# Residual input taken from a ring of kept input tiles instead of a second load

A Trainium2 kernel in raw Bass, reviewed for correctness before it was run.

## The reference

~~~python
import numpy as np
import jax
import jax.numpy as jnp
def _softmax(x, axis=-1):
    return jax.nn.softmax(x, axis=axis)
def _gelu(x):
    return jax.nn.gelu(x, approximate=True)
def _silu(x):
    return jax.nn.silu(x)
def _sigmoid(x):
    return jax.nn.sigmoid(x)
def _layernorm(x, axis=-1, eps=1e-05):
    m = jnp.mean(x, axis=axis, keepdims=True)
    v = jnp.var(x, axis=axis, keepdims=True)
    return (x - m) / jnp.sqrt(v + eps)
def _scatter_add(tgt, idx, src, axis=0):
    return tgt.at[idx].add(src)
def _segment_sum(src, seg, n):
    return jax.ops.segment_sum(src, seg, n)
kernel_name = 'mk_seq_postln_d1_jaxref_r8_4a6538'
def setup_inputs(seed: int=0):
    np.random.seed(seed)
    _w = jnp.asarray
    def _L0_attn_setup():
        import jax, jax.numpy as jnp
        import numpy as np
        D_MODEL = 128
        NUM_HEADS = 16
        HEAD_DIM = D_MODEL // NUM_HEADS
        MAX_SEQ_LEN = 256
        def _rope_tables(seq_len, head_dim):
            inv_freq = 1.0 / 10000.0 ** (jnp.arange(0, head_dim, 2, dtype=jnp.float32) / head_dim)
            pos = jnp.arange(seq_len, dtype=jnp.float32)
            freqs = jnp.einsum('i,j->ij', pos, inv_freq)
            return (jnp.cos(freqs), jnp.sin(freqs))
        def _apply_rope(x, cos_half, sin_half):
            x_even = x[..., ::2]
            x_odd = x[..., 1::2]
            rot_even = x_even * cos_half - x_odd * sin_half
            rot_odd = x_even * sin_half + x_odd * cos_half
            return jnp.stack([rot_even, rot_odd], axis=-1).reshape(x.shape)
        key = jax.random.key(seed)
        ks = jax.random.split(key, 9)
        B, S = (2, 256)
        glorot = lambda k: jax.random.normal(k, (D_MODEL, D_MODEL), dtype=jnp.float32) * (1.0 / np.sqrt(D_MODEL))
        return {'x': jax.random.normal(ks[0], (B, S, D_MODEL), dtype=jnp.float32), 'wq': glorot(ks[1]), 'bq': jnp.zeros((D_MODEL,), jnp.float32), 'wk': glorot(ks[2]), 'bk': jnp.zeros((D_MODEL,), jnp.float32), 'wv': glorot(ks[3]), 'bv': jnp.zeros((D_MODEL,), jnp.float32), 'wo': glorot(ks[4]), 'bo': jnp.zeros((D_MODEL,), jnp.float32)}
    _L0_attn_in = _L0_attn_setup()
    def _L0_ffn_setup():
        import jax, jax.numpy as jnp
        import numpy as np
        H = 128
        E = 8
        B, S = (4, 256)
        key = jax.random.key(seed)
        k1, k2, k3, k4 = jax.random.split(key, 4)
        x = jax.random.normal(k1, (B, S, H), dtype=jnp.float32)
        wg = jax.random.normal(k2, (H, E), dtype=jnp.float32) * 0.02
        W = jax.random.normal(k3, (E, H, H), dtype=jnp.float32) * 0.02
        b = jax.random.normal(k4, (E, H), dtype=jnp.float32) * 0.02
        return {'x': x, 'wg': wg, 'W': W, 'b': b}
    _L0_ffn_in = _L0_ffn_setup()
    _d = {'L0_attn_x': _L0_attn_in['x'], 'L0_attn_wq': _L0_attn_in['wq'], 'L0_attn_bq': _L0_attn_in['bq'], 'L0_attn_wk': _L0_attn_in['wk'], 'L0_attn_bk': _L0_attn_in['bk'], 'L0_attn_wv': _L0_attn_in['wv'], 'L0_attn_bv': _L0_attn_in['bv'], 'L0_attn_wo': _L0_attn_in['wo'], 'L0_attn_bo': _L0_attn_in['bo'], 'L0_ffn_wg': _L0_ffn_in['wg'], 'L0_ffn_W': _L0_ffn_in['W'], 'L0_ffn_b': _L0_ffn_in['b']}
    _x0 = _d['L0_attn_x']
    _d['L0_attn_x'] = jax.random.normal(jax.random.fold_in(jax.random.key(seed), 1), (16, 256, 128), dtype=_x0.dtype)
    del _x0
    return _d
def reference(L0_attn_x, L0_attn_wq, L0_attn_bq, L0_attn_wk, L0_attn_bk, L0_attn_wv, L0_attn_bv, L0_attn_wo, L0_attn_bo, L0_ffn_wg, L0_ffn_W, L0_ffn_b):
    def _L0_attn_ref(x, wq, bq, wk, bk, wv, bv, wo, bo):
        import jax, jax.numpy as jnp
        import numpy as np
        D_MODEL = 128
        NUM_HEADS = 16
        HEAD_DIM = D_MODEL // NUM_HEADS
        MAX_SEQ_LEN = 256
        def _rope_tables(seq_len, head_dim):
            inv_freq = 1.0 / 10000.0 ** (jnp.arange(0, head_dim, 2, dtype=jnp.float32) / head_dim)
            pos = jnp.arange(seq_len, dtype=jnp.float32)
            freqs = jnp.einsum('i,j->ij', pos, inv_freq)
            return (jnp.cos(freqs), jnp.sin(freqs))
        def _apply_rope(x, cos_half, sin_half):
            x_even = x[..., ::2]
            x_odd = x[..., 1::2]
            rot_even = x_even * cos_half - x_odd * sin_half
            rot_odd = x_even * sin_half + x_odd * cos_half
            return jnp.stack([rot_even, rot_odd], axis=-1).reshape(x.shape)
        B, S, _ = x.shape
        q = (x @ wq + bq).reshape(B, S, NUM_HEADS, HEAD_DIM)
        k = (x @ wk + bk).reshape(B, S, NUM_HEADS, HEAD_DIM)
        v = (x @ wv + bv).reshape(B, S, NUM_HEADS, HEAD_DIM)
        cos, sin = _rope_tables(S, HEAD_DIM)
        cos = cos[None, :, None, :]
        sin = sin[None, :, None, :]
        q = _apply_rope(q, cos, sin)
        k = _apply_rope(k, cos, sin)
        q = q.transpose(0, 2, 1, 3)
        k = k.transpose(0, 2, 1, 3)
        v = v.transpose(0, 2, 1, 3)
        scores = jnp.einsum('bhqd,bhkd->bhqk', q, k) / jnp.sqrt(jnp.float32(HEAD_DIM))
        causal = jnp.where(jnp.tril(jnp.ones((S, S), jnp.float32)) == 0, -1000000000.0, 0.0)
        scores = scores + causal
        attn = jax.nn.softmax(scores, axis=-1)
        out = jnp.einsum('bhqk,bhkd->bhqd', attn, v)
        out = out.transpose(0, 2, 1, 3).reshape(B, S, D_MODEL)
        return out @ wo + bo
    def _L0_ffn_ref(x, wg, W, b):
        import jax, jax.numpy as jnp
        import numpy as np
        H = 128
        E = 8
        B, S = (4, 256)
        Bb, Ss, Hh = x.shape
        Ee = wg.shape[1]
        T = Bb * Ss
        C = T // Ee
        xt = x.reshape(T, Hh)
        logits = xt @ wg
        probs = jax.nn.softmax(logits, axis=-1)
        idx = jnp.argmax(probs, axis=-1)
        mask = jax.nn.one_hot(idx, Ee, dtype=xt.dtype)
        locations = jnp.cumsum(mask, axis=0) - mask
        mask = mask * (locations < C).astype(xt.dtype)
        gate = jnp.sum(probs * mask, axis=-1)
        loc_s = jnp.sum(locations * mask, axis=-1).astype(jnp.int32)
        loc_oh = jax.nn.one_hot(loc_s, C, dtype=xt.dtype)
        dispatch = mask[:, :, None] * loc_oh[:, None, :]
        combine = gate[:, None, None] * dispatch
        exp_in = jnp.einsum('tec,th->ech', dispatch, xt)
        exp_out = jnp.einsum('ech,efh->ecf', exp_in, W) + b[:, None, :]
        out = jnp.einsum('tec,ecf->tf', combine, exp_out)
        return out.reshape(Bb, Ss, Hh)
    x = L0_attn_x
    x = _layernorm(x + _L0_attn_ref(x, L0_attn_wq, L0_attn_bq, L0_attn_wk, L0_attn_bk, L0_attn_wv, L0_attn_bv, L0_attn_wo, L0_attn_bo), axis=-1)
    x = _layernorm(x + _L0_ffn_ref(x, L0_ffn_wg, L0_ffn_W, L0_ffn_b), axis=-1)
    return x
_drawn_inputs = setup_inputs
def setup_inputs(seed=0):
    import zlib
    import numpy as np
    out = dict(_drawn_inputs(seed))
    spreads = {'L0_attn_bq': (0.0, 0.456),
     'L0_attn_bk': (0.0, 0.573),
     'L0_attn_bv': (0.0, 0.1),
     'L0_attn_bo': (0.0, 0.1)}
    factors = {'L0_ffn_b': 8.0}
    for name, (base, spread) in spreads.items():
        noise = np.random.default_rng([zlib.crc32(name.encode()), seed]).standard_normal(out[name].shape)
        drawn = base * np.exp(spread * noise) if base else spread * noise
        out[name] = jnp.asarray(drawn.astype(out[name].dtype))
    for name, factor in factors.items():
        out[name] = (out[name] * factor).astype(out[name].dtype)
    return out
~~~

## The kernel before

This version passed the check below.

Parts that the change does not touch are left out, as marked.

~~~python
import numpy as np
import concourse.bass as bass
from concourse import mybir
from contextlib import ExitStack
B, S, D = 16, 256, 128
H, HD = 16, 8
E = 8
TOK_TILES = S // 128
CAPACITY = B * S // E
PAIRS, PH = 8, 2
BLK = 64
NBLK = S // BLK
TERMS = 6
Q_PARTS, K_PARTS = ((0, 1, 2), (3, 4), (5,)), ((0, 3, 5), (1, 4), (2,))
SCORE_ROWS = PH * HD * TERMS
MAX_ROWS = 3 * (H // 2)
ONE_ROW = SCORE_ROWS + MAX_ROWS
EPS = 1e-5
NEG = -3.0e9
BIG = float(2.0 ** 100)
SCALE = float(1.0 / np.sqrt(np.float32(HD)))
SHIFT = 20.0
PARTS = 3
V_ROWS = PH * PARTS + PH
G_OUT = V_ROWS * HD
V_ROW = PAIRS * HD
CHUNKS = [((0,), (2 * h, 2 * h + 1)) for h in range(4)]
CHUNKS += [((2,), (0, 1, 2, 3)), ((2,), (4, 5, 6, 7)), ((3,), tuple(range(PAIRS)))]
CHUNKS += [((1,), (2 * h, 2 * h + 1)) for h in range(4)]
NCH = len(CHUNKS)
B_CHUNKS = [(0, (2 * h, 2 * h + 1)) for h in range(4)] + [(1, (g,)) for g in range(PAIRS)]
NB = len(B_CHUNKS)
N_FIRST = 4
LOWS = "DPADPDADPDAP"
SLOTS = 64
PE_AT = dict(
# ... lines 37 to 41 left out
ACT_AT = dict(
# ... lines 43 to 45 left out
DVE_AT = dict(
    low=(160, 163, 165, 167, 172, 174, 177, 193, 195, 205, 206, 221),
    a=(89, 91, 94, 97, 100, 105, 109, 111, 128, 134, 140), sel=(280, 290), inv=(212, 218), add=339, z1=230,
    x1=(234, 235), stats2=341, x1l=240, xl=5, vrest=104, lg=(258, 260, 263, 264, 265, 266), rope=16,
    g=(271, 274, 278, 279, 284))
POOL_AT = dict(
    low=(129, 135, 136, 139, 141, 143, 145, 146, 148, 149, 150, 192), norm=(195, 196), rs1=202, parts=80, vparts=76,
    seen=211, rot=2, rest=(5, 6, 9), out=334)
LAST_AT = [dict(e=(286, 287, 301, 307), sel=(287, 331), add=337), dict()]
CONSTS = {}
def _layout():
    at = 0
    for name, w in (("ident", 128), ("before", 128), ("cos", S), ("sin", S), ("mask_a", BLK), ("mask_b", BLK),
                    ("stacked", BLK), ("head_is", PH), ("tie", E), ("max_sel", H // 2)):
        CONSTS[name] = (at, w)
        at += w
    return at
NCONST = _layout()
# ... lines 64 to 73 left out
def b_width(k):
    return 192 if B_CHUNKS[k][0] == 0 else 448
def b_columns(k):
    return b_width(k) * len(B_CHUNKS[k][1])
def b_parts(k):
    t, groups = B_CHUNKS[k]
    blocks = ((1, 64, 64), (0, 0, 128)) if t == 0 else ((3, 192, 64), (2, 128, 128), (1, 128, 128), (0, 128, 128))
    return [(j, g, b_width(k) * i + sum(w for _, _, w in blocks[:n]), q, w)
            for i, g in enumerate(groups) for n, (j, q, w) in enumerate(blocks)]
def pv_tiles(k):
    t, groups = B_CHUNKS[k]
    blocks = (1, 0) if t == 0 else (3, 2, 1, 0)
    return [(g, j, n == 0, 256 * i + 128 * n) for i, g in enumerate(groups) for n, j in enumerate(blocks)]
def lows_of(who, k=NB):
    return LOWS[:k].count(who)
LOW_SEM = dict(D="low_dve", P="low_pool", A="low_act")
def layer_kernel(nc, x, wq, bq, wk, bk, wv, bv, wo, bo, wg, W, b, const, expert_rows, out):
    f32, fr, bf, hf = mybir.dt.float32, mybir.dt.float32r, mybir.dt.bfloat16, mybir.dt.float16
    ALU, ACT, AX = mybir.AluOpType, mybir.ActivationFunctionType, mybir.AxisListType
    x_t = x.rearrange("b (n p) d -> b p n d", p=128)
    out_t = out.rearrange("b (n p) d -> b p n d", p=128)
    shape = [B, 2, PH, HD, TERMS, PAIRS, S]
    plain = nc.dram_tensor("plain_parts", shape, bf, kind="Internal").ap()
    with ExitStack() as ctx:
        def sb(name, shape, dt=f32):
            return ctx.enter_context(nc.sbuf_tensor(name, shape, dt))
        def pb(name, shape):
            return ctx.enter_context(nc.psum_tensor(name, shape, f32))
        def sem(name):
            return ctx.enter_context(nc.semaphore(name))
# ... lines 104 to 119 left out
        high, low = sb("high", [128, NB, 512], hf), sb("low", [128, NB, 512], hf)
        we_hi, we_lo = sb("we_hi", [128, E, 128], fr), sb("we_lo", [128, E, 128], fr)
        wg_in = sb("wg_in", [128, E])
        wg_parts = sb("wg_parts", [128, 2, E], fr)
        rot_cs = sb("rot_cs", [128, 2, 2, S])
        rot_c, rot_s = rot_cs[:, 0], rot_cs[:, 1]
        rows_in = sb("rows_in", [E, E * 128])
        b_row = sb("b_row", [1, E * 128])
        route_rows = sb("route_rows", [128, E * 128], fr)
        ident_bf = sb("ident_bf", [128, 128], bf)
        mask_a_bf, mask_b_bf = sb("mask_a_bf", [128, BLK], bf), sb("mask_b_bf", [128, BLK], bf)
        stacked_bf = sb("stacked_bf", [128, BLK], bf)
        before_bf, ones_bf = sb("before_bf", [128, 128], bf), sb("ones_bf", [128, 128], bf)
        zero = sb("zero", [128, 1])
        one, minus_half = sb("one", [1, 128]), sb("minus_half", [128, 2])
        x_in = sb("x_in", [128, 2, 128])
        xt_hi = [sb(f"xt_hi{p}", [128, S], fr) for p in range(2)]
        xt_lo = [sb(f"xt_lo{p}", [128, S], fr) for p in range(2)]
        rot = sb("rot", [128, 2, S])
        rot_1, rot_2, rot_3 = (sb(f"rot_{i}", [128, 2, S], bf) for i in (1, 2, 3))
        rot_rest = sb("rot_rest", [128, 2, S])
        v_parts = sb("v_parts", [128, 2, PH, PARTS, V_ROW], bf)
        v_rest = sb("v_rest", [128, 2, 128])
        q_diag = [sb(f"q_diag{p}", [128, PAIRS, NBLK, PH, BLK], bf) for p in range(2)]
        k_plain = [sb(f"k_plain{p}", [128, PAIRS, S], bf) for p in range(2)]
        row_max = sb("row_max", [128, NBLK, PAIRS])
        max_wide, max_rest = sb("max_wide", [128, NBLK, H]), sb("max_rest", [128, NBLK, H])
        max_parts = sb("max_parts", [128, NBLK, 64], bf)
        max_rows = sb("max_rows", [2 * MAX_ROWS, S], bf)
        v_mov = [sb(f"v_mov{p}", [128, NBLK, V_ROWS, V_ROW], bf) for p in range(2)]
        k_diag = [sb(f"k_diag{p}", [128, PAIRS, NBLK, PH, BLK], bf) for p in range(2)]
        q_plain = [sb(f"q_plain{p}", [128, PAIRS, S], bf) for p in range(2)]
        pv_rows = sb("pv_rows", [128, 2, PAIRS, G_OUT])
        inv_den = sb("inv_den", [128, 2, H])
        two_parts, all_parts = sb("two_parts", [128, H, HD]), sb("all_parts", [128, H, HD])
        attn_rows = sb("attn_rows", [128, 2, 128])
        attn = sb("attn", [128, S])
        x_res, y_last = sb("x_res", [128, 2, 128]), sb("y_last", [128, 2, 128])
        z1, z2 = sb("z1", [128, 2, 128]), sb("z2", [128, 2, 128])
        x1 = [sb(f"xn{p}", [128, 2, 128]) for p in range(2)]
        minus_mean = sb("minus_mean", [128, 2])
        y_sel, y_out = sb("y_sel", [128, 2, 128]), sb("y_out", [128, 2, 128])
        st1, mv1, rs1 = sb("st1", [128, 2, 6]), sb("mv1", [128, 2, 2]), sb("rs1", [128, 2])
        st2, mv2, rs2 = sb("st2", [128, 2, 6]), sb("mv2", [128, 2, 2]), sb("rs2", [128, 2])
        x1t_hi, x1t_lo = sb("x1t_hi", [128, S], fr), sb("x1t_lo", [128, S], fr)
        logits = sb("logits", [128, 2, E])
        top, below, e_gate = sb("top", [128, 2]), sb("below", [128, 2, E]), sb("e_gate", [128, 2, E])
        e_sum, gate = sb("e_sum", [128, 2]), sb("gate", [128, 2])
        rank, first = sb("rank", [128, 2, E]), sb("first", [128, 2])
        chosen, chosen_f = sb("chosen", [128, 2, E], bf), sb("chosen_f", [128, 2, E])
        seen = sb("seen", [128, E], bf)
        gate_last = sb("gate_last", [128, 2])
        kept, n_kept, gate_kept = sb("kept", [128, 2, E]), sb("n_kept", [128, 2]), sb("gate_kept", [128, 2])
        route = sb("route", [128, S], fr)
        ps_ab = pb("ps_ab", [128, 4, 512])
        ps_a, ps_b = [ps_ab[:, i, :] for i in range(2)], [ps_ab[:, i, :] for i in range(2, 4)]
        ps_pv = pb("ps_pv", [128, PAIRS, G_OUT])
        ps_m = pb("ps_m", [128, 2, 512])
        ps_n = pb("ps_n", [128, 512])
        y_and_x = ps_n[:, 0:2 * 128].rearrange("p (t f) -> p t f", t=2)
        ps_log = ps_n[:, 0:4 * E].rearrange("p (t w e) -> p t w e", t=2, w=2)
        ps_loc = ps_n[:, 32:32 + 2 * E].rearrange("p (t e) -> p t e", t=2)
        ps_route = ps_n[0:E, 64:64 + S]
        names = []
        names += """w_loaded vw_loaded ident_loaded late_loaded tables_loaded x_loaded res_loaded parts_written
                    aops_loaded0 aops_loaded1 bops_loaded0 bops_loaded1 maxrows_loaded v_loaded
                    one_loaded stored""".split()
        names += """start_dve start_pool start_act swapped w_split consts_done bias_ps bias_done late_dve late_pe out_parted""".split()
        names += """xt_ready xh_done xl_done qk_ready roped rot_done""".split()
        names += """rot1_done rest_done rot2_done rot3_done""".split()
        names += """a_ready a_taken widened parted ex_ready maxrows_done v_ready v1_done vrest_done v2_done v3_done""".split()
        names += """b_ready exp_done subtracted low_dve low_pool low_act pv_ready""".split()
        names += """pv_copied den_done two_done all_done normed turned attn_done y_ready st1_done mv1_done ve1_done
                    rs1_done x1_done""".split()
        names += """x1t_ready x1h_done x1l_done logits_ready logits_done top_done below_done egate_done gate_sum
                    gate_done rank_done first_done chosen_done seen_done loc_ready route_done kept_done nkept_done gk_done
                    moe_ready moe_taken""".split()
        names += """z2_done st2_done mv2_done ve2_done rs2_done nm_done out_done last_done last_stored""".split()
        s_ = {name: sem(name) for name in names}
        def after(eng, name, t, per=1, k=0):
# ... lines 200 to 207 left out
        def parts_free(eng, a):
            after(eng, "parts_written", a, PARTS_WRITTEN)
        def of_seq(v, t):
            return v[t] if isinstance(t, int) else v[bass.ds(t, 1)].squeeze(0)
        def diag_block(t, g, j):
            return t[:, g, j, :, :].rearrange("p h r -> p (h r)")
        def diag_rows(t, hl):
            n = HD * TERMS
            return t[n * hl:n * hl + n, :, :, hl, :].rearrange("p g j r -> p (g j) r")
        def head_rows(parts, hl):
            return parts[hl].rearrange("d t g (j r) -> (d t) (g j) r", r=BLK)
        def max_part(i):
            return max_parts[:, :, 0:2 * MAX_ROWS].rearrange("p j (half t m) -> p j half t m", half=2, t=3)[:, :, :, i, :]
        def by_half(t):
            return t[:, :, :].rearrange("p j (half m) -> p j half m", half=2)
        def expert_bank(d, t):
            return ps_ab[:, 2 * t:2 * t + 2, :] if is_step(d, B - 1) else ps_m
        def x1_of(d, p):
            return x_res if is_step(d, B - 1) else x1[p]
        def gate_of(d):
            return gate_last if is_step(d, B - 1) else gate_kept
        def fine(buf, k):
            n = len(B_CHUNKS[k][1])
            return buf[:, k, :].rearrange("p (g x) -> p g x", g=n)[:, :, BLK:]
        def b_scores(k):
            return ps_b[k % 2][:, 0:b_columns(k)].rearrange("p (g x) -> p g x", x=b_width(k))
        def kept_probs(k):
            return probs[:, lows_of("P", k) % 2, 0:b_columns(k)].rearrange("p (g x) -> p g x", x=b_width(k))
        def low_ready(eng, c, k):
            after(eng, LOW_SEM[LOWS[k]], c, lows_of(LOWS[k]), lows_of(LOWS[k], k + 1))
        def bank_free(eng, c, k):
            if LOWS[k] == "P":
                after(eng, "exp_done", c, NB, k + 1)
            else:
                low_ready(eng, c, k)
        def is_step(s, which):
            return isinstance(s, int) and s == which
        def has(t):
            return not isinstance(t, int) or 0 <= t < B
        def maxima_bank(t, k):
            return (ps_a + ps_b)[k % 4] if is_step(t, 0) else ps_a[k % 2]
        def due(table, name, s, slot, p, half):
            at = table[name]
            for k, pos in enumerate(at if isinstance(at, tuple) else (at,)):
                for lag in range(6):
                    t = s + 2 - lag
                    where = LAST_AT[t - (B - 2)].get(name) if isinstance(t, int) and B - 2 <= t < B else None
                    place = pos if where is None else where[k] if isinstance(where, tuple) else where
                    if place == SLOTS * lag + slot and has(t):
                        yield k, t, (p + lag) % 2, half(2 - lag)
        block = ctx.enter_context(nc.Block())
        def all_steps(eng, step):
            for s in range(-2, B + 2):
                step(s, s % 2, lambda o: (s + o) // 2)
        W_LOADED, VW_LOADED, LATE_LOADED = 4 * 16, 3 * 16, 5 * 16
        PARTS_WRITTEN, OPS_LOADED = 2 * TERMS * 16, (1 + PH) * 16
        @block.sync
        def _(sp):
            sp.dma_start(cst[:, 0:128], const[:, 0:128]).then_inc(s_["ident_loaded"], 16)
            sp.dma_start(x_in[:, :, :], of_seq(x_t, 0)).then_inc(s_["x_loaded"], 16)
            for i, wa, ba in ((0, wq, bq), (2, wk, bk)):
                sp.dma_start(w_in[:, i, :], wa).then_inc(s_["w_loaded"], 16)
                sp.dma_start(bias_rows[:, i, :], ba.rearrange("(o n) -> o n", o=1)).then_inc(s_["w_loaded"], 16)
            sp.dma_start(w_in[:, 4, :], wv).then_inc(s_["vw_loaded"], 16)
            for i, a in ((4, bv), (5, bo)):
                sp.dma_start(bias_rows[:, i, :], a.rearrange("(o n) -> o n", o=1)).then_inc(s_["vw_loaded"], 16)
            sp.dma_start(cst[:, 128:NCONST], const[:, 128:NCONST]).then_inc(s_["tables_loaded"], 16)
            w = s_["late_loaded"]
            sp.dma_start(w_exp[:, :, :], W.rearrange("e f h -> f e h")).then_inc(w, 16)
            sp.dma_start(wo_in[:, :], wo).then_inc(w, 16)
            sp.dma_start(wg_in[:, :], wg).then_inc(w, 16)
            sp.dma_start(b_row[:, :], b.rearrange("(o e) f -> o (e f)", o=1)).then_inc(w, 16)
            sp.dma_start(rows_in[:, :], expert_rows[0:E, :]).then_inc(w, 16)
            def load_q_plain(b, p):
                qp = of_seq(plain, b)[0]
                sp.dma_start(q_plain[p][0:SCORE_ROWS, :, :], qp.rearrange("h d t g x -> (h d t) g x"))\
                    .then_inc(s_[f"bops_loaded{p}"], 16)
            def load_k_diag(b, p, hl):
                kp = of_seq(plain, b)[1]
                sp.dma_start(diag_rows(k_diag[p], hl), head_rows(kp, hl)).then_inc(s_[f"bops_loaded{p}"], 16)
            def step(s, p, half):
                n, a, b, c, d, e = s + 2, s + 1, s, s - 1, s - 2, s - 3
                q = 1 - p
                b_ahead = has(b) and not (is_step(s, 0) or is_step(s, 1))
                if has(n) and not is_step(s, -2):
                    after(sp, "xt_ready", n)
                    sp.dma_start(x_in[:, :, :], of_seq(x_t, n)).then_inc(s_["x_loaded"], 16)
                if has(d):
                    after(sp, "y_ready", d)
                    sp.dma_start(x_res[:, :, :], of_seq(x_t, d)).then_inc(s_["res_loaded"], 16)
                if b_ahead:
                    after(sp, "b_ready", b - 2, NB, NB)
                    load_q_plain(b, p)
                def write(src, part, done):
                    if has(a):
                        after(sp, done, a, 1, 1)
                        for qk, taus in ((0, Q_PARTS[part]), (1, K_PARTS[part])):
                            for tau in taus:
                                sp.dma_start(of_seq(plain, a)[qk, :, :, tau].rearrange("h d g x -> (h d) (g x)"),
                                             src[:, qk, :]).then_inc(s_["parts_written"], 16)
                if not (is_step(s, -1) or is_step(s, 0)):
                    write(rot_1, 0, "rot1_done")
                if b_ahead:
                    load_k_diag(b, p, 0)
                write(rot_2, 1, "rot2_done")
                if b_ahead:
                    load_k_diag(b, p, 1)
                write(rot_3, 2, "rot3_done")
                if has(b) and not is_step(s, 0):
                    load_v(b, p)
                if has(a):
                    after(sp, "parts_written", a, PARTS_WRITTEN, PARTS_WRITTEN)
                    qp, kp = of_seq(plain, a)[0], of_seq(plain, a)[1]
                    if is_step(s, -1) or is_step(s, 0):
                        sp.wait_ge(s_["start_pool"], 1 + 2 * a)
# ... lines 323 to 327 left out
                    if is_step(s, -1) or is_step(s, 0):
                        if is_step(s, -1):
                            sp.wait_ge(s_["start_act"], 1)
                        else:
                            sp.wait_ge(s_["start_pool"], 4)
                        sp.dma_start(words(q_plain[q][ONE_ROW:ONE_ROW + 1, :, :].rearrange("p g x -> p (g x)")),
# ... lines 334 to 351 left out
            for t in range(2):
                sp.wait_ge(s_["last_done"], t + 1)
                sp.dma_start(of_seq(out_t, B - 1)[:, t, :], y_last[:, t, :]).then_inc(s_["last_stored"], 16)
        @block.gpsimd
        def _(pool):
# ... lines 357 to 361 left out
            def output(e):
# ... lines 363 to 372 left out
                after(pool, "out_done", e, 1, 1)
                pool.dma_start(of_seq(out_t, e), y_out[:, :, :]).then_inc(s_["stored"], 16)
            def normalise(d, t):
                parts = pv_rows[:, t, :, 0:PH * PARTS * HD].rearrange("p g (h i x) -> p g h i x", h=PH, i=PARTS)
# ... lines 377 to 410 left out
            def step(s, p, half):
                for slot in range(SLOTS):
# ... lines 413 to 458 left out
                    for k, n, _, _ in due(POOL_AT, "rest", *now):
# ... lines 460 to 466 left out
                        elif k == 1:
                            after(pool, "rest_done", n, 1, 1)
                            pool.tensor_copy(rot_2[:, :, :], rot_rest[:, :, :]).then_inc(s_["rot2_done"], 1)
                        else:
                            after(pool, "rot2_done", n, 1, 1)
                            pool.tensor_tensor(rot_3[:, :, :], rot_rest[:, :, :], rot_2[:, :, :], ALU.subtract)\
# ... lines 473 to 482 left out
        def _(act):
            def mark_heads(p):
                act.wait_ge(s_["tables_loaded"], 16)
                if p == 0:
                    act.wait_ge(s_["start_act"], 1)
                else:
                    act.wait_ge(s_["start_pool"], 4)
                rows = slice(SCORE_ROWS, ONE_ROW + 1)
# ... lines 491 to 496 left out
            def copy_products(c, t):
                after(act, "pv_ready", c, NB, NB if t else N_FIRST)
                after(act, "normed", c, 2, t - 1)
                act.activation(pv_rows[:, t, :, :], ps_pv[:, :, :], ACT.Copy).then_inc(s_["pv_copied"], 1)
            def write_part_1(n):
                after(act, "rot1_done", n, 1, 1)
                for qk, taus in ((0, Q_PARTS[0]), (1, K_PARTS[0])):
                    for tau in taus:
                        act.dma_start(of_seq(plain, n)[qk, :, :, tau].rearrange("h d g x -> (h d) (g x)"),
                                      rot_1[:, qk, :]).then_inc(s_["parts_written"], 16)
            def narrow_tables():
                act.wait_ge(s_["tables_loaded"], 16)
                for to, name in ((ident_bf, "ident"), (mask_a_bf, "mask_a"), (mask_b_bf, "mask_b"), (stacked_bf, "stacked"),
                                 (before_bf, "before")):
                    act.activation(to[:, :], C(name), ACT.Copy)
                act.activation(minus_ident[:, :], C("ident"), ACT.Copy, scale=-1.0).then_inc(s_["consts_done"], 1)
            act.wait_ge(s_["start_dve"], 1)
            act.activation(words(k_diag[0][:, :, :, :, :].rearrange("p g j h r -> p (g j h r)")),
# ... lines 515 to 517 left out
            def step(s, p, half):
                for slot in range(SLOTS):
# ... lines 520 to 534 left out
                    for _, d, _, _ in due(ACT_AT, "attn", *now):
                        after(act, "turned", d, 1, 1)
                        act.activation(attn[:, :], ps_n[:, 0:S], ACT.Copy).then_inc(s_["attn_done"], 1)
                    for _, d, _, _ in due(ACT_AT, "x1h", *now):
                        after(act, "x1t_ready", d, 1, 1)
                        act.activation(x1t_hi[:, :], ps_n[:, 0:S], ACT.Copy).then_inc(s_["x1h_done"], 1)
                    for _, n, pn, _ in due(ACT_AT, "xh", *now):
                        after(act, "xt_ready", n, 1, 1)
                        after(act, "v_ready", n - 2, 1, 1)
                        act.activation(xt_hi[pn][:, :], ps_m[:, 1, 0:S], ACT.Copy).then_inc(s_["xh_done"], 1)
                        if is_step(n, 0):
                            narrow_tables()
# ... lines 547 to 586 left out
        def _(dve):
            dve.memset(zero[:, :], 0.0).then_inc(s_["start_dve"], 1)
            dve.memset(one[:, :], 1.0)
            dve.wait_ge(s_["w_loaded"], W_LOADED)
            for i in (0, 2):
                for t, rows in ((w_in, 128), (bias_rows, 1)):
# ... lines 593 to 614 left out
            def split_wv():
                dve.wait_ge(s_["vw_loaded"], VW_LOADED)
                as_drawn_v = w_in[:, 4, :].rearrange("p (g h d) -> p g h d", g=PAIRS, h=PH)
                dve.tensor_copy(head_first(w_hi[:, 4, :]), as_drawn_v).then_inc(s_["w_split"], 1)
# ... lines 619 to 621 left out
                dve.wait_ge(s_["bias_ps"], 1)
                dve.tensor_copy(bias_cols[:, :], ps_n[:, 0:5]).then_inc(s_["bias_done"], 1)
                dve.wait_ge(s_["bias_done"], 1)
                dve.wait_ge(s_["tables_loaded"], 16)
            def split_first():
                dve.wait_ge(s_["roped"], 1)
# ... lines 628 to 634 left out
            def start_late():
# ... lines 636 to 646 left out
                for i in range(PARTS):
                    dve.memset(rows_1[32 * i:32 * i + 1, :], 1.0)
                dve.tensor_copy(out_rows[0:1, :], ps_n[0:1, 0:128]).then_inc(s_["out_parted"], 1)
                dve.wait_ge(s_["out_parted"], 1)
                dve.tensor_tensor(out_rest[:, :], ps_n[0:1, 0:128], out_rows[0:1, :], ALU.subtract)\
# ... lines 652 to 658 left out
            def start_last():
                dve.memset(ones_bf[:, :], 1.0)
                dve.memset(route[:, :].bitcast(f32), 1.0)
                dve.wait_ge(s_["late_loaded"], LATE_LOADED)
                dve.tensor_copy(wg_parts[:, 0, :], wg_in[:, :])
                dve.wait_ge(s_["start_pool"], 2)
# ... lines 665 to 700 left out
            def step(s, p, half):
                for slot in range(SLOTS):
# ... lines 703 to 743 left out
                    for _, b, _, _ in due(DVE_AT, "vrest", *now):
                        after(dve, "v1_done", b, 1, 1)
                        after(dve, "v3_done", b)
                        dve.tensor_tensor(v_rest[:, :, :].rearrange("p t (h x) -> p t h x", h=PH),
                                          ps_m[:, 0, 0:256].rearrange("p (t h x) -> p t h x", t=2, h=PH),
                                          v_parts[:, :, :, 0, :], ALU.subtract).then_inc(s_["vrest_done"], 1)
                    for k, d, _, _ in due(DVE_AT, "lg", *now):
# ... lines 751 to 766 left out
                        elif k == 4:
                            after(dve, "rank_done", d, 1, 1)
                            dve.tensor_reduce(first[:, :], rank[:, :, :], AX.X, ALU.max).then_inc(s_["first_done"], 1)
                        else:
                            after(dve, "first_done", d, 1, 1)
                            after(dve, "seen_done", d, 2)
# ... lines 773 to 776 left out
                    for _, n, _, _ in due(DVE_AT, "rope", *now):
# ... lines 778 to 781 left out
                        for i in range(2):
                            dve.scalar_tensor_tensor(out=rot_c[:, i, :], in0=ps_m[:, 0, S * i:S * i + S],
                                                     scalar=bias_cols[:, 2 * i:2 * i + 1], in1=C("cos"),
                                                     op0=ALU.add, op1=ALU.mult)
                            last = dve.scalar_tensor_tensor(out=rot_s[:, i, :], in0=ps_m[:, 1, S * i:S * i + S],
                                                            scalar=bias_cols[:, 2 * i + 1:2 * i + 2], in1=C("sin"),
                                                            op0=ALU.add, op1=ALU.mult)
# ... lines 789 to 795 left out
                    for k, d, _, _ in due(DVE_AT, "g", *now):
# ... lines 797 to 807 left out
                        elif k == 3:
                            after(dve, "gate_sum", d, 1, 1)
                            dve.reciprocal(gate[:, :], e_sum[:, :]).then_inc(s_["gate_done"], 1)
                        else:
                            after(dve, "nkept_done", d, 1, 1)
                            after(dve, "gate_done", d, 1, 1)
# ... lines 814 to 820 left out
            for t in range(2):
                dve.tensor_scalar(y_last[:, t, :], z1[:, t, :], mv1[:, t, 0:1], rs1[:, t:t + 1],
                                  ALU.subtract, ALU.mult).then_inc(s_["last_done"], 1)
        @block.tensor
        def _(pe):
            pe.wait_ge(s_["ident_loaded"], 16)
            def turn_bias():
                pe.wait_ge(s_["swapped"], 2)
                pe.wait_ge(s_["vw_loaded"], VW_LOADED)
                for i in range(5):
                    row = bias_turned[0:1, i, :] if i < 4 else bias_rows[0:1, 4, :]
                    mm = pe.matmul(ps_n[:, i:i + 1], row, one[0:1, 0:1], start=(i == 0), stop=True,
                                   skip_group_check=True)
                mm.then_inc(s_["bias_ps"], 1)
            def start_late():
                pe.wait_ge(s_["late_loaded"], LATE_LOADED)
                pe.wait_ge(s_["roped"], 2)
                pe.wait_ge(s_["bias_done"], 1)
                for e in range(E):
                    mm = pe.transpose(ps_m[:, e // 4, 128 * (e % 4):128 * (e % 4) + 128], w_exp[:, e, :], C("ident"))
                mm.then_inc(s_["late_pe"], 1)
                pe.wait_ge(s_["late_dve"], 1)
                pe.matmul(ps_n[:, 0:128], bv_wide[:, :], wo_in[:, :], start=True, stop=False)
                pe.matmul(ps_n[:, 0:128], one[0:1, :], bias_rows[0:1, 5, :], start=False, stop=True).then_inc(s_["late_pe"], 1)
                pe.wait_ge(s_["late_dve"], 5)
            def three(out, st, mv, start, stop):
# ... lines 847 to 858 left out
            def experts(d, t, h):
                if h == 0 and t == 0:
                    if has(d + 4):
                        after(pe, "roped", d + 4, 1, 1)
                    else:
                        after(pe, "vrest_done", d + 2, 1, 1)
                elif h == 0:
# ... lines 866 to 890 left out
            def step(s, p, half):
                for slot in range(SLOTS):
# ... lines 893 to 912 left out
                    for k, t, at, turn in due(PE_AT, "a", *now):
                        if k == 0:
                            if is_step(t, 0):
                                pe.wait_ge(s_["consts_done"], 1)
                            after(pe, f"aops_loaded{at}", turn, OPS_LOADED, OPS_LOADED)
                        after(pe, "a_taken", t, NCH, max(k - (3 if is_step(t, 0) else 1), 0))
                        masks_a(maxima_bank(t, k), CHUNKS[k])
                        for j, g, col in parts_of(CHUNKS[k]):
# ... lines 921 to 939 left out
                    for _, b, _, _ in due(PE_AT, "ex", *now):
# ... lines 941 to 943 left out
                        for i in range(NBLK // 2):
                            mm = pe.matmul(ps_n[:, BLK * i:BLK * i + BLK],
                                           max_parts[:, 2 * i:2 * i + 2, :].rearrange("p i m -> p (i m)"), stacked_bf[:, :],
                                           start=(i == 0), stop=True, skip_group_check=True)
                        mm.then_inc(s_["ex_ready"], 1)
                    for k, d, _, _ in due(PE_AT, "e", *now):
                        if not is_step(d, B - 1):
                            experts(d, k // 2, k % 2)
                    for _, d, _, _ in due(PE_AT, "turn", *now):
                        after(pe, "normed", d, 2, 2)
                        after(pe, "maxrows_done", d + 2)
                        for t in range(2):
                            mm = pe.transpose(ps_n[:, 128 * t:128 * t + 128], attn_rows[:, t, :], C("ident"))
                        mm.then_inc(s_["turned"], 1)
                    for _, d, _, _ in due(PE_AT, "y", *now):
                        after(pe, "attn_done", d, 1, 1)
                        for t in range(2):
                            pe.matmul(ps_n[:, 128 * t:128 * t + 128], attn[:, 128 * t:128 * t + 128], wo_in[:, :],
                                      start=(t == 0), stop=False, skip_group_check=True)
                            pe.matmul(ps_n[:, 128 * t:128 * t + 128], rows_1[:, :], out_rows[:, :],
                                      start=False, stop=False, skip_group_check=True)
                        after(pe, "res_loaded", d, 16, 16)
                        for t in range(2):
                            mm = pe.matmul(ps_n[:, 128 * t:128 * t + 128], C("ident"), x_res[:, t, :],
                                           start=False, stop=True, skip_group_check=True)
                        mm.then_inc(s_["y_ready"], 1)
                    for _, d, pd, _ in due(PE_AT, "x1t", *now):
                        after(pe, "x1_done", d, 2, 2)
                        for t in range(2):
                            mm = pe.transpose(ps_n[:, 128 * t:128 * t + 128], x1_of(d, pd)[:, t, :], C("ident"))
                        mm.then_inc(s_["x1t_ready"], 1)
                    for _, b, pb_, _ in due(PE_AT, "v", *now):
                        if is_step(b, 0):
                            pe.wait_ge(s_["w_split"], 4)
                        after(pe, "moe_taken", b - 3, 2, 2)
                        for t in range(2):
                            tok = slice(128 * t, 128 * t + 128)
                            mm = three(ps_m[:, 0, tok], (xt_hi[pb_][:, tok], xt_lo[pb_][:, tok]),
                                       (w_hi[:, 4, :], w_lo[:, 4, :]), t == 0, t == 1)
                        mm.then_inc(s_["v_ready"], 1)
                    for _, n, _, _ in due(PE_AT, "xt", *now):
                        after(pe, "x_loaded", n, 16, 16)
                        if is_step(n, 1):
                            pe.wait_ge(s_["roped"], 1)
                        after(pe, "moe_taken", n - 5, 2, 2)
                        for t in range(2):
                            mm = pe.transpose(ps_m[:, 1, 128 * t:128 * t + 128], x_in[:, t, :], C("ident"))
                        mm.then_inc(s_["xt_ready"], 1)
                    for _, n, pn, _ in due(PE_AT, "qk", *now):
                        if is_step(n, 0):
                            turn_bias()
                        after(pe, "xl_done", n, 1, 1)
                        after(pe, "vrest_done", n - 2, 1, 1)
                        if is_step(n, 0):
                            pe.wait_ge(s_["w_split"], 2)
                        for i in range(2):
                            for o in range(2):
                                mm = three(ps_m[:, o, S * i:S * i + S], (w_hi[:, 2 * i + o, :], w_lo[:, 2 * i + o, :]),
                                           (xt_hi[pn][:, :], xt_lo[pn][:, :]), i == 0, i == 1)
                        mm.then_inc(s_["qk_ready"], 1)
                        if is_step(n, 1):
                            start_late()
# ... lines 1006 to 1016 left out
                    for _, d, _, _ in due(PE_AT, "loc", *now):
# ... lines 1018 to 1024 left out
                        for t in range(2):
                            mm = pe.transpose(ps_route[:, 128 * t:128 * t + 128], chosen_f[:, t, :], C("ident"))
                        mm.then_inc(s_["loc_ready"], 1)
                        if is_step(d, B - 1):
                            last_experts(d)
            all_steps(pe, step)
def constants():
# ... lines 1032 to 1035 left out
    p = np.arange(128)
    put("ident", np.eye(128))
    put("before", (p[:, None] < p[None, :]))
    inv_freq = (np.float32(1) / np.float32(10000) ** (np.arange(0, HD, 2, dtype=np.float32) / np.float32(HD))).astype(np.float32)
# ... lines 1040 to 1055 left out
_INS = ['L0_attn_x', 'L0_attn_wq', 'L0_attn_bq', 'L0_attn_wk', 'L0_attn_bk', 'L0_attn_wv', 'L0_attn_bv', 'L0_attn_wo',
        'L0_attn_bo', 'L0_ffn_wg', 'L0_ffn_W', 'L0_ffn_b']
def kernel(**inputs):
# ... lines 1059 to 1069 left out
    for name, a in arrays.items():
        args.append(nc.dram_tensor(name, a.shape, _mybir.dt.from_np(a.dtype), kind="ExternalInput").ap())
    args.append(nc.dram_tensor("out_0_dram", (B, S, D), _mybir.dt.float32, kind="ExternalOutput").ap())
# ... lines 1073 to 1076 left out
~~~

## The change

Each sequence of `x` was fetched from DRAM twice: once into `x_in` for the transpose that feeds q, k and v, and again into `x_res` for the residual add. This version keeps the first copy on chip in a ring of `KEPT = 5` tiles and lets the residual matmul read `x_in[d % KEPT]`. That removes `x_res`, its DMA and the `res_loaded` semaphore. A slot is refilled only once `y_ready` shows that the residual of the sequence five earlier has been taken.

~~~diff
--- before.py
+++ after.py
@@ -10,8 +10,9 @@
 PAIRS, PH = 8, 2
 BLK = 64
 NBLK = S // BLK
 TERMS = 6
+KEPT = 5
 Q_PARTS, K_PARTS = ((0, 1, 2), (3, 4), (5,)), ((0, 3, 5), (1, 4), (2,))
 SCORE_ROWS = PH * HD * TERMS
 MAX_ROWS = 3 * (H // 2)
 ONE_ROW = SCORE_ROWS + MAX_ROWS
@@ -131,9 +132,9 @@
         stacked_bf = sb("stacked_bf", [128, BLK], bf)
         before_bf, ones_bf = sb("before_bf", [128, 128], bf), sb("ones_bf", [128, 128], bf)
         zero = sb("zero", [128, 1])
         one, minus_half = sb("one", [1, 128]), sb("minus_half", [128, 2])
-        x_in = sb("x_in", [128, 2, 128])
+        x_in = [sb(f"x_in{i}", [128, 2, 128]) for i in range(KEPT)]
         xt_hi = [sb(f"xt_hi{p}", [128, S], fr) for p in range(2)]
         xt_lo = [sb(f"xt_lo{p}", [128, S], fr) for p in range(2)]
         rot = sb("rot", [128, 2, S])
         rot_1, rot_2, rot_3 = (sb(f"rot_{i}", [128, 2, S], bf) for i in (1, 2, 3))
@@ -153,9 +154,9 @@
         inv_den = sb("inv_den", [128, 2, H])
         two_parts, all_parts = sb("two_parts", [128, H, HD]), sb("all_parts", [128, H, HD])
         attn_rows = sb("attn_rows", [128, 2, 128])
         attn = sb("attn", [128, S])
-        x_res, y_last = sb("x_res", [128, 2, 128]), sb("y_last", [128, 2, 128])
+        y_last = sb("y_last", [128, 2, 128])
         z1, z2 = sb("z1", [128, 2, 128]), sb("z2", [128, 2, 128])
         x1 = [sb(f"xn{p}", [128, 2, 128]) for p in range(2)]
         minus_mean = sb("minus_mean", [128, 2])
         y_sel, y_out = sb("y_sel", [128, 2, 128]), sb("y_out", [128, 2, 128])
@@ -180,9 +181,9 @@
         ps_log = ps_n[:, 0:4 * E].rearrange("p (t w e) -> p t w e", t=2, w=2)
         ps_loc = ps_n[:, 32:32 + 2 * E].rearrange("p (t e) -> p t e", t=2)
         ps_route = ps_n[0:E, 64:64 + S]
         names = []
-        names += """w_loaded vw_loaded ident_loaded late_loaded tables_loaded x_loaded res_loaded parts_written
+        names += """w_loaded vw_loaded ident_loaded late_loaded tables_loaded x_loaded parts_written
                     aops_loaded0 aops_loaded1 bops_loaded0 bops_loaded1 maxrows_loaded v_loaded
                     one_loaded stored""".split()
         names += """start_dve start_pool start_act swapped w_split consts_done bias_ps bias_done late_dve late_pe out_parted""".split()
         names += """xt_ready xh_done xl_done qk_ready roped rot_done""".split()
@@ -222,9 +223,9 @@
             return t[:, :, :].rearrange("p j (half m) -> p j half m", half=2)
         def expert_bank(d, t):
             return ps_ab[:, 2 * t:2 * t + 2, :] if is_step(d, B - 1) else ps_m
         def x1_of(d, p):
-            return x_res if is_step(d, B - 1) else x1[p]
+            return x_in[(B - 2) % KEPT] if is_step(d, B - 1) else x1[p]
         def gate_of(d):
             return gate_last if is_step(d, B - 1) else gate_kept
         def fine(buf, k):
             n = len(B_CHUNKS[k][1])
@@ -263,9 +264,9 @@
         PARTS_WRITTEN, OPS_LOADED = 2 * TERMS * 16, (1 + PH) * 16
         @block.sync
         def _(sp):
             sp.dma_start(cst[:, 0:128], const[:, 0:128]).then_inc(s_["ident_loaded"], 16)
-            sp.dma_start(x_in[:, :, :], of_seq(x_t, 0)).then_inc(s_["x_loaded"], 16)
+            sp.dma_start(x_in[0][:, :, :], of_seq(x_t, 0)).then_inc(s_["x_loaded"], 16)
             for i, wa, ba in ((0, wq, bq), (2, wk, bk)):
                 sp.dma_start(w_in[:, i, :], wa).then_inc(s_["w_loaded"], 16)
                 sp.dma_start(bias_rows[:, i, :], ba.rearrange("(o n) -> o n", o=1)).then_inc(s_["w_loaded"], 16)
             sp.dma_start(w_in[:, 4, :], wv).then_inc(s_["vw_loaded"], 16)
@@ -289,13 +290,10 @@
                 n, a, b, c, d, e = s + 2, s + 1, s, s - 1, s - 2, s - 3
                 q = 1 - p
                 b_ahead = has(b) and not (is_step(s, 0) or is_step(s, 1))
                 if has(n) and not is_step(s, -2):
-                    after(sp, "xt_ready", n)
-                    sp.dma_start(x_in[:, :, :], of_seq(x_t, n)).then_inc(s_["x_loaded"], 16)
-                if has(d):
-                    after(sp, "y_ready", d)
-                    sp.dma_start(x_res[:, :, :], of_seq(x_t, d)).then_inc(s_["res_loaded"], 16)
+                    after(sp, "y_ready", n - KEPT + 1)
+                    sp.dma_start(x_in[n % KEPT][:, :, :], of_seq(x_t, n)).then_inc(s_["x_loaded"], 16)
                 if b_ahead:
                     after(sp, "b_ready", b - 2, NB, NB)
                     load_q_plain(b, p)
                 def write(src, part, done):
@@ -961,11 +959,10 @@
                             pe.matmul(ps_n[:, 128 * t:128 * t + 128], attn[:, 128 * t:128 * t + 128], wo_in[:, :],
                                       start=(t == 0), stop=False, skip_group_check=True)
                             pe.matmul(ps_n[:, 128 * t:128 * t + 128], rows_1[:, :], out_rows[:, :],
                                       start=False, stop=False, skip_group_check=True)
-                        after(pe, "res_loaded", d, 16, 16)
                         for t in range(2):
-                            mm = pe.matmul(ps_n[:, 128 * t:128 * t + 128], C("ident"), x_res[:, t, :],
+                            mm = pe.matmul(ps_n[:, 128 * t:128 * t + 128], C("ident"), x_in[d % KEPT][:, t, :],
                                            start=False, stop=True, skip_group_check=True)
                         mm.then_inc(s_["y_ready"], 1)
                     for _, d, pd, _ in due(PE_AT, "x1t", *now):
                         after(pe, "x1_done", d, 2, 2)
@@ -986,9 +983,9 @@
                         if is_step(n, 1):
                             pe.wait_ge(s_["roped"], 1)
                         after(pe, "moe_taken", n - 5, 2, 2)
                         for t in range(2):
-                            mm = pe.transpose(ps_m[:, 1, 128 * t:128 * t + 128], x_in[:, t, :], C("ident"))
+                            mm = pe.transpose(ps_m[:, 1, 128 * t:128 * t + 128], x_in[n % KEPT][:, t, :], C("ident"))
                         mm.then_inc(s_["xt_ready"], 1)
                     for _, n, pn, _ in due(PE_AT, "qk", *now):
                         if is_step(n, 0):
                             turn_bias()
~~~

## The check

The check is the build for the chip, then a run in the instruction-level simulator with its race detector on. The run must end, and the outputs must be finite and agree with the reference within bounds. The ways it can end:

A. it passes
B. a data race: two accesses to the same memory (SBUF, PSUM or DRAM) that nothing orders, a PSUM bank conflict among them
C. a semaphore race: a wait that different increments can meet, or an increment or clear that is not ordered with a wait and can change what the wait sees
D. deadlock or hang: instructions wait on each other for ever, whether the build finds the cycle, the simulator stops, or the run times out
E. NaN or inf turns up in an output or on the way
F. wrong values: finite, but they differ from the reference by more than the check allows
G. a read of memory that was never written or still holds another tile's data, or an access out of bounds
H. the build refuses the kernel: no space, an operand or instruction that the hardware rules do not allow, or a check of the builder such as low-precision accumulation
I. the chip stops the program with an error

## The review, before the run

**Slot reuse.** Sequence n overwrites the slot of n-5. The new guard is `after(sp, "y_ready", n - KEPT + 1)`. Other uses, such as `after(pe, "x_loaded", n, 16, 16)`, show that `after` waits for `per*t + k`. The guard is therefore `y_ready >= n-4`, meaning y(0..n-5) are done. For n=5 it waits for 1, and y(0) was the last reader of slot 0. The transpose of n-5 ran earlier on the same PE queue. Safe.

**Residual read.** y(d) has no load wait of its own. PE already waited for `x_loaded` before xt(d), in program order. Slot d%5 is not refilled until y(d) has signalled. Safe.

**Last sequence.** `x1_of` now returns `x_in[(B - 2) % KEPT]`, slot 4. It holds sequence 14, and no sequence 19 exists to refill it. y(14) precedes y(15) on PE, and x1(15) derives from y(15). The shape and dtype match `x_res`. Safe.

**Deadlock.** The SP step for n=s+2 waits for y(s-3). The removed `x_res` load in the same step waited for the same value (`y_ready >= d`, d=s-2). No new cycle.

**Space and indices.** Four more 1 KiB tiles less one gives +3 KiB per partition. The visible buffers come to about 144 KiB against roughly 208 KiB usable. `all_steps` uses Python integers, so `n % KEPT` is static. Negative targets already occur (`n - 5` for `moe_taken`), so `after` must skip them.

**Numerics.** The identity matmul reads the same fp32 data. No change.

**The semaphore `x_loaded`.** This deserves the least trust. All loads of x increment this one semaphore by 16. PE waits at intermediate values: 16 for xt(0), 32 for xt(1), and so on.

Previously `after(sp, "xt_ready", n)` meant that load n was issued only after xt(n-1), which had itself consumed `x_loaded >= 16n`. So only one x load was ever in flight. The change deletes that wait. The `y_ready` guard protects the slot's bytes but does not order load n after the wait for load n-1.

Tracing the start:
- SP issues load 0 into `x_in[0]`, then the weight, bias and table DMAs, with no wait among them.
- Step -2 skips the x load and has no valid a, b or d, so SP waits for nothing.
- Step -1 has n=1. The guard target is 1-4 = -3, so there is no wait, and load 1 into `x_in[1]` is issued.
- PE's xt(0) waits for `x_loaded >= 16` while loads 0 and 1 can both be in flight.

Each DMA's 16 increments arrive as its engines finish, so 8 from load 0 and 8 from load 1 would also satisfy 16. The transpose would then read an `x_in[0]` that has only partly landed. The Trainium skill's page "DMA: Bandwidth & Descriptors" names this hazard and asks for one semaphore per in-flight slot. It also says that sharing a queue does not order completions.

Step 0 issues load 2. Before it, SP has waited for `rot2_done` and `rot3_done` of sequence 0, which prove xt(0) but not visibly xt(1). The `y_ready` guards for n=1 to 4 all have targets at or below zero. In later steps, hidden SP waits may incidentally follow xt(n-1) through PE order. Nothing can do that for load 1.

Other multi-DMA semaphores in the visible code are waited on only at their totals (`W_LOADED`, `VW_LOADED`, `LATE_LOADED`). The operand loads use one semaphore per parity (`aops_loaded0`/`1`, `bops_loaded0`/`1`). `x_loaded` did not get that split along with its five slots.

A detector that checks semaphore ordering should report load 1's increment as unordered with the wait for 16. If it instead reported the consequence, it would be a data race on `x_in[0]`. The values would probably still be right in simulated time, because load 0 has a long head start.

Chances: A 14%, B 7%, C 74%, D 1%, E 0.5%, F 1%, G 1%, H 1%, I 0.5%.

Forecast: C.

## The result

The version failed with a semaphore race.

~~~text
SemaphoreRace: SP (I-67) increments semaphore 105:x_loaded from 16 to 32 and is not ordered after PE (I-4889)'s wait for it >= 16, which can be met by SP (I-53) (incremented it to 16) and also by this update: on hardware the wait may pass after either.
~~~

## The repair

A later version passed the same check. Against the failing version:

~~~diff
--- before.py
+++ after.py
@@ -218,19 +218,19 @@
         def head_rows(parts, hl):
             return parts[hl].rearrange("d t g (j r) -> (d t) (g j) r", r=BLK)
         def max_part(i):
             return max_parts[:, :, 0:2 * MAX_ROWS].rearrange("p j (half t m) -> p j half t m", half=2, t=3)[:, :, :, i, :]
         def by_half(t):
             return t[:, :, :].rearrange("p j (half m) -> p j half m", half=2)
         def expert_bank(d, t):
             return ps_ab[:, 2 * t:2 * t + 2, :] if is_step(d, B - 1) else ps_m
         def x1_of(d, p):
-            return x_in[(B - 2) % KEPT] if is_step(d, B - 1) else x1[p]
+            return x_in[(B - 1) % KEPT] if is_step(d, B - 1) else x1[p]
         def gate_of(d):
             return gate_last if is_step(d, B - 1) else gate_kept
         def fine(buf, k):
             n = len(B_CHUNKS[k][1])
             return buf[:, k, :].rearrange("p (g x) -> p g x", g=n)[:, :, BLK:]
         def b_scores(k):
             return ps_b[k % 2][:, 0:b_columns(k)].rearrange("p (g x) -> p g x", x=b_width(k))
         def kept_probs(k):
             return probs[:, lows_of("P", k) % 2, 0:b_columns(k)].rearrange("p (g x) -> p g x", x=b_width(k))
@@ -285,18 +285,19 @@
                     .then_inc(s_[f"bops_loaded{p}"], 16)
             def load_k_diag(b, p, hl):
                 kp = of_seq(plain, b)[1]
                 sp.dma_start(diag_rows(k_diag[p], hl), head_rows(kp, hl)).then_inc(s_[f"bops_loaded{p}"], 16)
             def step(s, p, half):
                 n, a, b, c, d, e = s + 2, s + 1, s, s - 1, s - 2, s - 3
                 q = 1 - p
                 b_ahead = has(b) and not (is_step(s, 0) or is_step(s, 1))
                 if has(n) and not is_step(s, -2):
+                    after(sp, "xt_ready", n)
                     after(sp, "y_ready", n - KEPT + 1)
                     sp.dma_start(x_in[n % KEPT][:, :, :], of_seq(x_t, n)).then_inc(s_["x_loaded"], 16)
                 if b_ahead:
                     after(sp, "b_ready", b - 2, NB, NB)
                     load_q_plain(b, p)
                 def write(src, part, done):
                     if has(a):
                         after(sp, done, a, 1, 1)
                         for qk, taus in ((0, Q_PARTS[part]), (1, K_PARTS[part])):
~~~

## Which parts matter

Each of these was run through the same check:

- only the part of the repair at lines 227 to 227 (from `return x_in[(B - 2) % KEPT] if is_step(d, B - 1) else x1[p]`) of the failing version: failed with a semaphore race, as before
- only the part of the repair at lines 294 to 294 (from `after(sp, "y_ready", n - KEPT + 1)`) of the failing version: passed the check

## Why

All fetches of `x` for the transpose count on one semaphore, `x_loaded`, each with `.then_inc(s_["x_loaded"], 16)`. The tensor engine waits at running values through `after(pe, "x_loaded", n, 16, 16)`: 16 for sequence 0, 32 for sequence 1. The body of `after` is left out above. These targets follow from reading its arguments as `per*t + k`, and the message's `>= 16` fits that.

A wait for 16 means "load 0 has landed" only if load 1 cannot add to the count before load 0 has landed. Before the change, `after(sp, "xt_ready", n)` gave that order. Load n was issued only after transpose n-1 had signalled `xt_ready`, and the tensor engine had passed its wait for 16n before that transpose.

The change replaces this line with `after(sp, "y_ready", n - KEPT + 1)`. That guard answers another question: whether the old contents of slot `n % KEPT` are still needed. For n = 1 its target is -3, so it holds nothing back.

In code order, SP issues load 0. It then issues four weight and bias DMAs, three for v and the output bias, one for the tables and five late ones, with no wait among them. Step -2 skips the `x` load. Step -1 issues load 1 first. That makes load 1 the fourteenth DMA after load 0, which matches the message's I-53 and I-67 if each instruction takes one number. Load 1 takes the count from 16 to 32, and nothing places it after the wait for 16 at I-4889. Its increments can therefore help meet that wait, which is what the tool reports.

The repair has two parts, and the runs separate them. Line 294 alone, which puts `after(sp, "xt_ready", n)` back beside the `y_ready` guard, passed. Line 227 alone still failed with the semaphore race.

Line 294 is a cure and does not merely silence the check. With it, only loads 0 to n-1 can have touched `x_loaded` when the tensor engine waits for 16n, so the full count proves that load n-1 has landed. The `y_ready` wait has a different job: it protects the slot's bytes. Whether the tensor engine's program order would already give that once `xt_ready` is waited for cannot be read here, since most of `PE_AT` is left out; no version without it was run.

Line 227 moves the last sequence's normalised rows from the slot of sequence 14 (slot 4) to that of sequence 15 (slot 0). It has nothing to do with this fault, and the version with slot 4 passed once line 294 was in. By the visible code both slots are free by then, because the residual matmuls of 14 and 15 come before `y_ready` of 15.

The restored wait again lets only one load of `x` count at a time. One semaphore per slot should also remove the ambiguity and allow earlier loads; not run.

The message names only load 1. Whether loads 2, 3 and later would also have been unordered is not settled, since SP waits and lines left out may order some of them.

## On a chip

It could do harm: each load posts its 16 increments engine by engine, so a count of 16 can be made of eight engines done with both loads while the other eight still owe part of load 0, and the transpose would read stale partitions of `x_in[0]`. The Trainium skill's page "DMA: Bandwidth & Descriptors" reports stale partitions on trn2 when two DMAs in flight shared a semaphore. Load 0 has thirteen DMAs of head start here, so by the code it would probably be rare; not run on a chip.

## The review in hindsight

The review was right on the letter and on the pair of instructions. What decided it was treating the deleted `after(sp, "xt_ready", n)` as having two jobs: guarding the single buffer and keeping one load at a time on `x_loaded`. It then put n = 1 into the new guard, got -3, and walked SP from load 0 to load 1 without meeting a wait.

One supporting sentence is inaccurate. It says that other multi-DMA semaphores in the visible code are "waited on only at their totals", apart from the operand loads. `parts_written` is also waited at a running value, in `after(sp, "parts_written", a, PARTS_WRITTEN, PARTS_WRITTEN)`. That semaphore needed its own argument: SP itself waits for each sequence's count before it goes on, but `write_part_1` lets the scalar engine add to it too, so that engine's order has to be checked as well. The conclusion does not depend on it.

## What to carry to other kernels

When one buffer becomes a ring, list everything the old reuse wait ordered before replacing it. A guard that frees a slot need not order neighbouring increments on a semaphore that all slots share. If several DMAs count on one semaphore and a consumer waits at running values, check that a DMA which a wait does not count is issued only after that wait, or after the issuer knows that the counted ones have landed; with one semaphore per slot, check the same between one refill of a slot and the next. Try the first trips in particular, where slot guards have targets at or below zero and hold nothing back.
